# A change to a kernel

A Trainium2 kernel in raw Bass. Each change is traced through the code before it is run; then its result is given, and at the end why.

## The inputs

From the reference program:

~~~python
kernel_name = 'mk_seq_preln_d2_jaxref_r8_a732f0'
~~~

The reference program's inputs, by name, type and shape:

~~~text
L0_attn_resid_pre: float32 [2, 512, 256]
L0_attn_W_Q: float32 [16, 256, 128]
L0_attn_W_K: float32 [16, 256, 128]
L0_attn_W_V: float32 [16, 256, 128]
L0_attn_W_O: float32 [16, 128, 256]
L0_attn_b_Q: float32 [16, 128]
L0_attn_b_K: float32 [16, 128]
L0_attn_b_V: float32 [16, 128]
L0_attn_b_O: float32 [256]
L0_ffn_gate_weight: float32 [16, 256]
L0_ffn_expert_bias: float32 [16]
L0_ffn_gate_proj: float32 [16, 128, 256]
L0_ffn_up_proj: float32 [16, 128, 256]
L0_ffn_down_proj: float32 [16, 256, 128]
L0_ffn_shared_gate: float32 [128, 256]
L0_ffn_shared_up: float32 [128, 256]
L0_ffn_shared_down: float32 [256, 128]
L1_attn_q_w: float32 [256, 256]
L1_attn_k_w: float32 [256, 256]
L1_attn_v_w: float32 [256, 256]
L1_attn_q_b: float32 [256]
L1_attn_k_b: float32 [256]
L1_attn_v_b: float32 [256]
L1_attn_out_w: float32 [256, 256]
L1_attn_out_b: float32 [256]
L1_ffn_gate_w: float32 [16, 256]
L1_ffn_expert_bias: float32 [16]
L1_ffn_w_gate: float32 [16, 128, 256]
L1_ffn_w_up: float32 [16, 128, 256]
L1_ffn_w_down: float32 [16, 256, 128]
L1_ffn_sw_gate: float32 [128, 256]
L1_ffn_sw_up: float32 [128, 256]
L1_ffn_sw_down: float32 [256, 128]
~~~

## The kernel

This version passes the check below. Parts that the changes do not touch are left out, as marked.

~~~python
import itertools
from contextlib import ExitStack
import numpy as np
import concourse.bass as bass
from concourse import mybir
ALU = mybir.AluOpType
ACT = mybir.ActivationFunctionType
AX = mybir.AxisListType
F32 = mybir.dt.float32
F32R = mybir.dt.float32r
BF16 = mybir.dt.bfloat16
P = 128
B, S, D = 2, 512, 256
T = B * S
NT = T // P
QT = S // P
DC = D // P
BANK = 512
LN_EPS = 1e-5
H0, DH0 = 16, 128
N0 = B * H0
SCALE0 = float(1.0 / np.sqrt(DH0))
E, I = 16, 128
TOPK = 4
GROUPS, GROUP_KEEP = 4, 2
GSIZE = E // GROUPS
RENORM_EPS = (1e-20, 0.0)
ROUTE_SCALE = (2.5, 1.0)
BIG = 3.0e38
H1, DH1 = 16, 16
SCALE1 = float(DH1) ** -0.5
PAIRS = H1 // 2
N1 = B * PAIRS
STK = 64
ROWS_S = 3 * DH1
ROWS_M = ROWS_S + 2
PARTS = ((0, 0), (1, 0), (0, 1))
EW_SLOTS = 5
RAW_SLOTS = 3
class Tiles:
    pass
def fp(ap):
    return ap.bitcast(F32)
def build_program(nc, a, out):
    es = ExitStack()
    with es:
        sems = {}
        def sem(name):
            if name not in sems:
                sems[name] = es.enter_context(nc.semaphore(name))
            return sems[name]
        cursor = [(nc.sbuf_base + 31) // 32 * 32]
        def sb(name, shape, dt=F32):
            t = nc.alloc_sbuf_tensor_at(name, shape, dt, offset=cursor[0])
            size = int(np.prod(shape[1:])) * (2 if dt == BF16 else 4)
            cursor[0] += (size + 31) // 32 * 32
            return t
# ... lines 58 to 101 left out
        def ffn_large(r, f):
            r.ew = [sb(f"ew{f}_{p}", [P, EW_SLOTS, 3 * D], F32R) for p in ("hi", "lo")]
            r.cwb = sb(f"cwb{f}", [P, 3, S])
            r.gu = sb(f"gu{f}", [P, 2, S])
            r.guw = sb(f"guw{f}", [P, 2, S])
            r.hid_at = cursor[0]
            r.hid = [sb(f"hid{f}_{p}", [P, 2, S], F32R) for p in ("hi", "lo")]
# ... lines 109 to 133 left out
        ff = [Tiles(), Tiles()]
# ... lines 135 to 173 left out
        ps = es.enter_context(nc.psum_tensor("ps", [P, 8, BANK], F32))
        cw_dram = [nc.dram_tensor(f"cw_dram{k}", (E, T), F32).ap() for k in range(2)]
        stk_dram = [nc.dram_tensor(f"stk_{t}", (N1 * P, S), F32).ap() for t in ("q", "k")]
        def known(v):
            return isinstance(v, int)
        def wait(eng, name, value):
            if not known(value) or value > 0:
                eng.wait_ge(sem(name), value)
        def valid(n, count):
            return not known(n) or 0 <= n < count
# ... lines 184 to 197 left out
        def ln_xn(dve, k, h):
            dve.wait_ge(sem("ln_rstd"), 2 * k + h + 1)
            for t in range(h * QT, (h + 1) * QT):
                dve.tensor_scalar(xn[:, t, :], x[:, t, :], meanvar[:, t, 0:1], rstd[:, t:t + 1],
                                  ALU.subtract, ALU.mult).then_inc(sem("xn"), 1)
        RING_T = ((2, 0), (2, 1), (3, 0))
        def ln_bank(k, h, c):
            if (k, h) in RING_T:
                return BANK_OF["xT", DC * (2 * k + h) + c]
            return {(0, 0): 4, (0, 1): 0, (1, 0): 5, (1, 1): 0, (3, 1): 2}[k, h] + c
        def ln_low(dve, k, h):
            for c in range(DC):
                g = DC * h + c
                dve.wait_ge(sem("xT_hi"), 2 * DC * k + g + 1)
                dve.tensor_tensor(xT_lo[:, c, h * S:(h + 1) * S], ps[:, ln_bank(k, h, c), :],
                                  fp(xT_hi[:, c, h * S:(h + 1) * S]), ALU.subtract).then_inc(sem("xT_lo"), 1)
        def ln_pool(pool, k, halves=(0, 1)):
            if k == 0 and 0 in halves:
                pool.memset(minus_half[:, :], -0.5).then_inc(sem("half"), 1)
                pool.wait_ge(sem("half"), 1)
            for h in halves:
                pool.wait_ge(sem("ln_var"), 2 * k + h + 1)
                pool.tensor_tensor(rstd[:, h * QT:(h + 1) * QT], vareps[:, h * QT:(h + 1) * QT], minus_half[:, h * QT:(h + 1) * QT],
                                   ALU.pow).then_inc(sem("ln_rstd"), 1)
        def ln_pe(pe, k, halves=(0, 1)):
            if k == 0:
                pe.wait_ge(sem("ident"), 16)
            for h in halves:
                for c in range(DC):
                    pe.wait_ge(sem("xn"), k * NT + QT * (h + 1))
                    if (k, h) in RING_T:
                        bank_wait(pe, "xT", DC * (2 * k + h) + c)
                    for t in range(QT):
                        last = pe.transpose(ps[:, ln_bank(k, h, c), t * P:(t + 1) * P],
                                            xn[:, h * QT + t, c * P:(c + 1) * P], ident[:, :])
                    last.then_inc(sem("xT_ps"), 1)
        def ln_act(act, k, halves=(0, 1)):
            for half in halves:
                for c in range(DC):
                    act.wait_ge(sem("xT_ps"), 2 * DC * k + DC * half + c + 1)
                    act.activation(xT_hi[:, c, half * S:(half + 1) * S], ps[:, ln_bank(k, half, c), :], ACT.Copy).then_inc(sem("xT_hi"), 1)
        ROW = [slice(S - P * (qi + 1), S) for qi in range(QT)]
        QORDER = (3, 2, 0, 1)
        SPOT = {3: (4, 0), 2: (3, 0), 0: (3, 3 * P), 1: (2, 0)}
        TSPOT = {0: (7, 0), 1: (3, P), 3: (3, 0), 2: (4, 2 * P)}
        TGROUP = ((0,), (1, 3), (2,))
        def of_tile(n, qi):
            return QT * (n - 1) + QORDER.index(qi) + 1
        def of_pair(n, t):
            return 2 * (n - 1) + t + 1
        def of_group(n, g):
            return len(TGROUP) * (n - 1) + g + 1
# ... lines 250 to 380 left out
        def wv_high(act, i):
            if valid(i + 4, N0):
                n = i + 4
                wait(act, "wv_ld", 16 * (n + 1))
                wait(act, "v_ps", i + 2 - odd())
                act.activation(wv[0][:, slot_of(4), :, odd(), :], wv_raw[:, :, :], ACT.Copy).then_inc(sem("wv_hi"), 1)
        def v_rows(dve, i):
            if valid(pair_head(i), N0):
                n = pair_head(i)
                col = (n % H0 if known(n) else n - batch[0] * H0) * DH0
                wait(dve, "v_ps", halves_by(i))
                wait(dve, "pv", i - odd())
                if known(i) and i in (-2, 2):
                    dve.wait_ge(sem("bv_rows"), 1 if i < 0 else 2)
                dve.tensor_tensor(v0[:, slot_of(2 - odd()), 2 * odd():2 * odd() + 2, :],
                                  ps[:, 2, :].rearrange("p (t d) -> p t d", t=2),
                                  bv_rows[:, bass.ds(col, 2 * DH0)].unsqueeze(1).broadcast_to([P, 2, 2 * DH0]),
                                  ALU.add).then_inc(sem("v0"), 1)
# ... lines 399 to 472 left out
            def head(n):
                return n % H0 if known(n) else n - batch[0] * H0
# ... lines 475 to 496 left out
        def par(ahead):
            return (quarter[0] + ahead) % 2
        def odd():
            return quarter[0] % 2
        def slot_of(ahead):
            return (quarter[0] + ahead) // 2 % 2
        def pair_head(i):
            return i + 2 - odd()
        def halves_by(i):
            return i + 3
# ... lines 507 to 521 left out
        def a0_at_sp(sp, i):
            if i == H0:
                ffn_sp(sp, 0)
            if i == N0 - 3:
                ew_load(sp, 0, RAW_SLOTS)
        def ones_sp(sp, t, g):
            rows = stk_dram[t].rearrange("(b h r) s -> b h r s", b=B, r=STK)
            sp.wait_ge(sem("ones"), 1)
            for h in range(B):
                sp.dma_start(rows[h, g * H1 // 2:(g + 1) * H1 // 2, ROWS_S:STK, :],
                             fp(ones_r[:, :])).then_inc(sem("ones_st"), 16)
        def a0_at_pool(pool, i):
# ... lines 534 to 551 left out
            if N0 - 4 <= i <= N0 - 2:
                pool.wait_ge(sem("rden"), i + 2)
                ew_low(pool, 0, i - (N0 - 4))
            if i == N0 - 2:
                ew_low(pool, 0, 3)
            if i == N0:
                wait_f(pool, 0, "cw", 1)
                ew_low(pool, 0, 4)
                ln_pool(pool, 1, (1,))
                ew_low(pool, 0, 5)
        def warm(pe, count, bank, src):
            for _ in range(count):
                pe.matmul(ps[:, bank, :], src[:, 0:P], src[:, 0:S], start=True, stop=True)
        def bias_rows(pe, k):
            for h in range(8 * k, 8 * k + 8):
                last = pe.transpose(ps[:, BV_BANK[k] + h % 8 // 4, h % 4 * P:(h % 4 + 1) * P],
                                    bqkv0[:, 2, h:h + 1].broadcast_to([P, P]), ident[:, :])
            last.then_inc(sem("bv_ps"), 1)
        def bias_rows_act(act, k):
            act.wait_ge(sem("bv_ps"), k + 1)
            act.activation(bv_rows[:, 8 * k * DH0:8 * (k + 1) * DH0], ps[:, BV_BANK[k]:BV_BANK[k] + 2, :].rearrange("p b s -> p (b s)"),
                           ACT.Copy).then_inc(sem("bv_rows"), 1)
# ... lines 574 to 607 left out
        def a0_at_act(act, i):
            if N0 - 5 <= i < N0 and i != N0 - 2:
                ew_high_act(act, 0, i - (N0 - 5))
            if i == -3:
# ... lines 612 to 679 left out
        BV_BANK = (2, 0)
        routes = {}
        M = E + 1
        ITEMS = [(m, h) for h in range(2) for m in range(M)]
        NI = len(ITEMS)
        ROUTED = list(itertools.accumulate(int(m > 0) for m, _ in ITEMS))
        LAG3 = 9
        LOOP_AT = 4
        SPLIT_AHEAD = 2
        CWB_SLOTS = 3
        SPREAD = (3, 0)
        SPREAD_BANK = (1, 0, 1)
        GU_BANKS = ((5, 6), (4, 7))
        GU_LATE = (2, 3)
        SCORET_BANK = {(0, 0): 2, (0, 1): 1, (1, 0): 7, (1, 1): 1}
        Y_BANK = {(0, 0): (2, 3), (0, 1): (0, 1), (1, 0): (4, 7), (1, 1): (0, 1)}
        CWT_BANK = {(0, 0): 0, (0, 1): 1, (1, 0): 7, (1, 1): 3}
        GATE_UP = slice(0, 2 * D)
        DOWN = slice(2 * D, 3 * D)
        T1_AT, LOGIT_AT, ROUTE_AT, CW1_AT = ((4, 10), (5, 11), (9, 12), (14, 16))
        TANH_ITEMS = (4, 5)
        ROUTE_PARTS = (4, 3)
        PAIR_UNTIL = 20
        PER_LAYER = {"gw_ld": 16, "ebias_ld": 32, "gw_hi": 1, "gw_lo": 1, "score_ps": 2, "score_e": 2, "scoreT_ps": 2, "score_rd": 2, "cw": 2, "cwT_ps": 2, "cwT": 2,
                     "cw_st": 32, "ew_lo": NI, "gate": NI, "up": NI, "silu": NI - TANH_ITEMS[0], "gu": NI, "guw": 2 * E,
                     "hid_hi": NI, "hid_lo": NI, "y": NI}
        PER_LAYER |= {f"ew_ld{k}": 16 * len(range(k, NI, RAW_SLOTS)) for k in range(RAW_SLOTS)}
        PER_LAYER |= {f"cwb_ld{k}": 16 * len(range(k + SPREAD[0], 2 * E, CWB_SLOTS)) for k in range(CWB_SLOTS)}
        def wait_f(eng, f, name, value):
            if value > 0:
                eng.wait_ge(sem(name), value + f * PER_LAYER[name])
        def half_of(t, h):
            return t[:, h * S:(h + 1) * S]
        def ready_f(eng, f, i):
            if ITEMS[i][0] > 0:
                wait_f(eng, f, "guw", ROUTED[i])
            else:
                wait_f(eng, f, "gu", i + 1)
        def downs_at(i):
            if i < LAG3:
                return (i - 3,)
            return (i - 3, i - 2) if i == LAG3 else (i - 2,)
        def gu_pair(f, i):
            if f == 0:
                return GU_BANKS[i % 2 if i < PAIR_UNTIL else 0]
            return GU_LATE if i >= M and i % 2 else GU_BANKS[0]
        def gu_before(f, i):
            same = [p for p in range(i) if gu_pair(f, p) == gu_pair(f, i)]
            return same[-1] + 1 if same else 0
        def ew_load(sp, f, i):
            wait_f(sp, f, "ew_lo", i + 1 - RAW_SLOTS)
            sp.dma_start(ew_raw[:, i % RAW_SLOTS, :], a[f"ew{f}"][ITEMS[i][0]]).then_inc(sem(f"ew_ld{i % RAW_SLOTS}"), 16)
        def ffn_sp(sp, f):
            sp.dma_start(gw_raw[:, :, :], a[f"gw{f}"]).then_inc(sem("gw_ld"), 16)
            sp.dma_start(ebias[:, :], a[f"ebias{f}"].partition_broadcast(P)).then_inc(sem("ebias_ld"), 16)
            sp.dma_start(lower4[:, :], a["lower4"].partition_broadcast(P)).then_inc(sem("ebias_ld"), 16)
            for i in range(RAW_SLOTS):
                ew_load(sp, f, i)
        def ffn_sp_run(sp, f):
            def cwb_load(r):
                h, m = divmod(r, E)
                if r >= SPREAD[f] + CWB_SLOTS:
                    wait_f(sp, f, "guw", r + 1 - CWB_SLOTS)
                sp.dma_start(ff[f].cwb[:, r % CWB_SLOTS, :], cw_dram[f][m, h * S:(h + 1) * S].partition_broadcast(P)
                             ).then_inc(sem(f"cwb_ld{r % CWB_SLOTS}"), 16)
            def cw_store(h):
                wait_f(sp, f, "cwT", h + 1)
                sp.dma_start(half_of(cw_dram[f], h), small.cwT[:, :]).then_inc(sem("cw_st"), 16)
                wait_f(sp, f, "cw_st", 16 * (h + 1))
            for i in range(RAW_SLOTS + (f == 0), 2 * RAW_SLOTS):
                ew_load(sp, f, i)
            cw_store(0)
            for r in range(SPREAD[f], SPREAD[f] + CWB_SLOTS):
                cwb_load(r)
            for i in range(2 * RAW_SLOTS, 3 * RAW_SLOTS - 1):
                ew_load(sp, f, i)
            for i, (m, h) in enumerate(ITEMS):
                if i == CW1_AT[f]:
                    cw_store(1)
                    for r in range(E, ROUTED[i - 1] + 2):
                        cwb_load(r)
                if m > 0 and SPREAD[f] + CWB_SLOTS <= ROUTED[i] + 1 < (E if i < CW1_AT[f] else 2 * E):
                    cwb_load(ROUTED[i] + 1)
                if f == 0:
                    a1_row_sp(sp, i)
                if LOOP_AT <= i + 1 and i + SPLIT_AHEAD + RAW_SLOTS < NI:
                    ew_load(sp, f, i + SPLIT_AHEAD + RAW_SLOTS)
        def logits(pe, f, h):
            pe.wait_ge(sem("xT_lo"), DC * (2 * (2 * f + 1) + h + 1))
            if h == 0:
                wait_f(pe, f, "gw_lo", 1)
            if (f, h) == (1, 0):
                bank_wait(pe, "logits", 0)
            for j in range(3 * DC):
                c, (pw, px) = j // 3, PARTS[j % 3]
                last = pe.matmul(ps[0:E, Y_BANK[f, h][0], :], small.gw[pw][:, c, :], half_of((xT_hi, xT_lo)[px][:, c, :], h),
                                 start=j == 0, stop=j == 3 * DC - 1)
            last.then_inc(sem("score_ps"), 1)
        def score_turn(pe, f, h):
            wait_f(pe, f, "score_e", h + 1)
            if (f, h) == (1, 0):
                bank_wait(pe, "scoreT", 0)
            for t in range(QT):
                last = pe.transpose(ps[:, SCORET_BANK[f, h], t * E:(t + 1) * E], small.sexp[:, t * P:(t + 1) * P], ident[0:E, 0:E])
            last.then_inc(sem("scoreT_ps"), 1)
        def cw_turn(pe, f, h):
            wait_f(pe, f, "cw", h + 1)
            if (f, h) == (0, 0):
                pe.wait_ge(sem("x_add"), 3)
            if (f, h) == (1, 0):
                bank_wait(pe, "cwT", 0)
            for t in range(QT):
                last = pe.transpose(ps[0:E, CWT_BANK[f, h], t * P:(t + 1) * P], small.cw[:, h, t, :], ident[:, :])
            last.then_inc(sem("cwT_ps"), 1)
        def cw_spread(pe, i):
            pe.wait_ge(sem("cwT"), 1)
            pe.wait_ge(sem("x_add"), 4)
            if i == 3:
                pe.wait_ge(sem("guw"), 1)
            r = ROUTED[i] - 1
            pe.matmul(ps[:, SPREAD_BANK[r], :], ident[0:E, r:r + 1].broadcast_to([E, P]), small.cwT[:, :],
                      start=True, stop=True).then_inc(sem("cw_spread"), 1)
        def cw_weighted(dve, i):
            r = ROUTED[i] - 1
            dve.wait_ge(sem("cw_spread"), r + 1)
            dve.wait_ge(sem("gu"), i + 1)
            if i >= 2:
                dve.wait_ge(sem("hid_lo"), i - 1)
            dve.tensor_tensor(ff[0].guw[:, i % 2, :], ff[0].gu[:, i % 2, :], ps[:, SPREAD_BANK[r], :], ALU.mult).then_inc(sem("guw"), 1)
        def gate(pe, f, i):
            m, h = ITEMS[i]
            pe.wait_ge(sem("xT_lo"), DC * (2 * (2 * f + 1) + h + 1))
            wait_f(pe, f, "ew_lo", i + 1)
            silu_done(pe, f, gu_before(f, i))
            if (f, i) == (1, 0):
                pe.wait_ge(sem("max"), TILES)
            if (f, i) == (1, M):
                wait_f(pe, f, "cwT", 2)
            for j in range(3 * DC):
                c, (pw, px) = j // 3, PARTS[j % 3]
                last = pe.matmul(ps[:, gu_pair(f, i)[0], :], ff[f].ew[pw][:, i % EW_SLOTS, c * P:(c + 1) * P],
                                 half_of((xT_hi, xT_lo)[px][:, c, :], h), start=j == 0, stop=j == 3 * DC - 1)
            last.then_inc(sem("gate"), 1)
        def up(pe, f, i):
            m, h = ITEMS[i]
            wait_f(pe, f, "gu", gu_before(f, i))
            for j in range(3 * DC):
                c, (pw, px) = j // 3, PARTS[j % 3]
                last = pe.matmul(ps[:, gu_pair(f, i)[1], :], ff[f].ew[pw][:, i % EW_SLOTS, (DC + c) * P:(DC + c + 1) * P],
                                 half_of((xT_hi, xT_lo)[px][:, c, :], h), start=j == 0, stop=j == 3 * DC - 1)
            last.then_inc(sem("up"), 1)
        def down(pe, f, i):
            m, h = ITEMS[i]
            wait_f(pe, f, "hid_lo", i + 1)
            if m == 0:
                wait_f(pe, f, "score_rd", h + 1)
                wait_f(pe, f, "cwT", h + 1 if (f, h) != (0, 0) else 0)
                if (f, h) == (1, 0):
                    pe.wait_ge(sem("znT"), QUADS - 1)
            for t in range(QT):
                for j, (pw, px) in enumerate(PARTS):
                    last = pe.matmul(ps[:, Y_BANK[f, h][t // 2], t % 2 * D:(t % 2 + 1) * D], ff[f].hid[px][:, i % 2, t * P:(t + 1) * P],
                                     ff[f].ew[pw][:, i % EW_SLOTS, DOWN], start=m == 0 and t % 2 == 0 and j == 0,
                                     stop=m == M - 1 and j == 2, skip_group_check=True)
            last.then_inc(sem("y"), 1)
        def row_pe(pe, f, i):
            if (f, i) == (1, 5):
                a1_last_pv(pe)
            gate(pe, f, i)
            if i == LOGIT_AT[f] + 1:
                score_turn(pe, f, 1)
            if f == 0:
                a1_row_pe(pe, i, 0)
            if (f, i) == (0, 4):
                cw_spread(pe, 3)
            up(pe, f, i)
            if f == 0:
                a1_row_pe(pe, i, 1)
            else:
                a1_tail_pe(pe, i)
            if (f, i) == (0, T1_AT[0]):
                wait_f(pe, f, "guw", 3)
                ln_pe(pe, 1, (1,))
            if i == LOGIT_AT[f]:
                logits(pe, f, 1)
            if i == CW1_AT[f]:
                cw_turn(pe, f, 1)
            for d in downs_at(i):
                down(pe, f, d)
            if (f, i) == (1, T1_AT[1]):
                ln_pe(pe, 3, (1,))
            if (f, i) == (0, ROW_T):
                ln_pe(pe, 2, (0,))
        def ffn_pe(pe, f, start):
            for i in range(start, NI):
                row_pe(pe, f, i)
            down(pe, f, NI - 2)
            if f == 0:
                a1_row_pe(pe, NI, 0)
            down(pe, f, NI - 1)
            if f == 0:
                a1_row_pe(pe, NI, 1)
        def score_exp(act, f, h):
            wait_f(act, f, "score_ps", h + 1)
            if 2 * f + h > 0:
                act.wait_ge(sem("scoreT_ps"), 2 * f + h)
            act.activation(small.sexp[:, :], ps[0:E, Y_BANK[f, h][0], :], ACT.Exp, scale=-1.0).then_inc(sem("score_e"), 1)
        def silu_of(act, f, i):
            wait_f(act, f, "gate", i + 1)
            if i >= 2:
                ready_f(act, f, i - 2)
            if i < TANH_ITEMS[f]:
                act.activation(ff[f].gu[:, i % 2, :], ps[:, gu_pair(f, i)[0], :], ACT.Tanh, scale=0.5).then_inc(sem("tanh"), 1)
            else:
                act.activation(ff[f].gu[:, i % 2, :], ps[:, gu_pair(f, i)[0], :], ACT.Silu).then_inc(sem("silu"), 1)
        def silu_done(eng, f, n):
            if n > TANH_ITEMS[f]:
                wait_f(eng, f, "silu", n - TANH_ITEMS[f])
            elif n > 0:
                eng.wait_ge(sem("gate_half"), TANH_ITEMS[0] * f + n)
        def silu_by_tanh(dve, f, i):
            half = ff[f].gu[:, i % 2, :]
            dve.wait_ge(sem("tanh"), TANH_ITEMS[0] * f + i + 1)
            dve.scalar_tensor_tensor(out=half, in0=half, scalar=1.0, in1=ps[:, gu_pair(f, i)[0], :],
                                     op0=ALU.add, op1=ALU.mult).then_inc(sem("gate_half"), 1)
        def hid_high(act, f, i):
            ready_f(act, f, i)
            wait_f(act, f, "y", i - 1)
            act.activation(ff[f].hid[0][:, i % 2, :], ff[f].guw[:, i % 2, :], ACT.Copy).then_inc(sem("hid_hi"), 1)
        def cw_take(act, f, h):
            wait_f(act, f, "cwT_ps", h + 1)
            if 2 * f + h > 0:
                act.wait_ge(sem("cw_st"), 16 * (2 * f + h))
            act.activation(small.cwT[:, :], ps[0:E, CWT_BANK[f, h], :], ACT.Copy).then_inc(sem("cwT"), 1)
        def ew_high(eng, f, i):
            wait_f(eng, f, f"ew_ld{i % RAW_SLOTS}", 16 * (i // RAW_SLOTS + 1))
            wait_f(eng, f, "y", i + 1 - EW_SLOTS)
        def ew_high_act(act, f, i):
            ew_high(act, f, i)
            act.activation(ff[f].ew[0][:, i % EW_SLOTS, :], ew_raw[:, i % RAW_SLOTS, :], ACT.Copy).then_inc(sem("ew_hi_act"), 1)
        def row_act(act, f, i):
            if (f, i) == (1, TAIL_ZT):
                read_out(act, QUADS - 1)
            if i > LAG3:
                hid_high(act, f, i - 1)
# ... lines 925 to 933 left out
            if i <= LAG3:
                hid_high(act, f, i - 1)
            if i + SPLIT_AHEAD < NI:
                ew_high_act(act, f, i + SPLIT_AHEAD)
            if f == 0:
                a1_row_act(act, i)
            if (f, i) == (1, T1_AT[1]):
                ln_act(act, 3, (1,))
        def ffn_act(act, f, start):
            for i in range(start, NI):
                row_act(act, f, i)
            hid_high(act, f, NI - 1)
            if f == 0:
                a1_row_act(act, NI)
        def ew_low(pool, f, i):
            pool.wait_ge(sem("ew_hi_act"), f * NI + i + 1)
            pool.tensor_tensor(ff[f].ew[1][:, i % EW_SLOTS, :], ew_raw[:, i % RAW_SLOTS, :], fp(ff[f].ew[0][:, i % EW_SLOTS, :]),
                               ALU.subtract).then_inc(sem("ew_lo"), 1)
        def gw_low(pool, f):
            wait_f(pool, f, "gw_hi", 1)
            pool.tensor_tensor(small.gw[1][:, :, :], gw_raw[:, :, :], fp(small.gw[0][:, :, :]), ALU.subtract).then_inc(sem("gw_lo"), 1)
            if f == 0:
                pool.memset(small.runs[:, :, :, :].rearrange("p k t e -> p (k t e)"), 0.0).then_inc(sem("route0"), 1)
        def weighted(pool, f, i):
            if ITEMS[i][0] == 0:
                return
            r = ROUTED[i] - 1
            wait_f(pool, f, f"cwb_ld{r % CWB_SLOTS}", 16 * ((r - SPREAD[f]) // CWB_SLOTS + 1))
            wait_f(pool, f, "gu", i + 1)
            wait_f(pool, f, "hid_lo", i - 1)
            pool.tensor_tensor(ff[f].guw[:, i % 2, :], ff[f].gu[:, i % 2, :], ff[f].cwb[:, r % CWB_SLOTS, :],
                               ALU.mult).then_inc(sem("guw"), 1)
        def row_pool(pool, f, i):
            if (f, i) == (0, ROW_STATS):
                ln_pool(pool, 2, (0,))
            weighted(pool, f, i)
            if i + SPLIT_AHEAD < NI:
                ew_low(pool, f, i + SPLIT_AHEAD)
            if (f, i) == (1, T1_AT[1] - 2):
                ln_pool(pool, 3, (1,))
            if f == 0:
                a1_row_pool(pool, i)
        def ffn_pool(pool, f, start):
            for i in range(start, NI):
                row_pool(pool, f, i)
        def gw_high(dve, f):
            wait_f(dve, f, "gw_ld", 16)
            dve.tensor_copy(small.gw[0][:, :, :], gw_raw[:, :, :]).then_inc(sem("gw_hi"), 1)
        def gated(dve, f, i):
            if i < TANH_ITEMS[f]:
                silu_by_tanh(dve, f, i)
            silu_done(dve, f, i + 1)
            wait_f(dve, f, "up", i + 1)
            dst = ff[f].gu
            if ITEMS[i][0] == 0:
                wait_f(dve, f, "hid_lo", i - 1)
                dst = ff[f].guw
            if i < TANH_ITEMS[f]:
                dve.scalar_tensor_tensor(out=dst[:, i % 2, :], in0=ff[f].gu[:, i % 2, :], scalar=0.5, in1=ps[:, gu_pair(f, i)[1], :],
                                         op0=ALU.mult, op1=ALU.mult).then_inc(sem("gu"), 1)
            else:
                dve.tensor_tensor(dst[:, i % 2, :], ff[f].gu[:, i % 2, :], ps[:, gu_pair(f, i)[1], :], ALU.mult).then_inc(sem("gu"), 1)
        def hid_low(dve, f, i):
            wait_f(dve, f, "hid_hi", i + 1)
            dve.tensor_tensor(ff[f].hid[1][:, i % 2, :], ff[f].guw[:, i % 2, :], fp(ff[f].hid[0][:, i % 2, :]),
                              ALU.subtract).then_inc(sem("hid_lo"), 1)
        def y_to_x(dve, f, h):
            wait_f(dve, f, "y", M * (h + 1))
            for k in range(2):
                t = QT * h + 2 * k
                dve.tensor_tensor(x[:, t:t + 2, :], x[:, t:t + 2, :],
                                  ps[:, Y_BANK[f, h][k], :].rearrange("p (t d) -> p t d", t=2), ALU.add).then_inc(sem("x_add"), 1)
        def row_dve(dve, f, i, route):
            if i == ROW_STATS:
                y_to_x(dve, f, 0)
                if f == 0:
                    ln_stats(dve, 2, 0)
            if f == 0:
                a1_row_dve(dve, i, 0)
            if i > LAG3:
                hid_low(dve, f, i - 1)
            gated(dve, f, i)
            if (f, i) == (0, T1_AT[0]):
                ln_low(dve, 1, 1)
            if f == 1:
                a1_tail_dve(dve, i)
            if i <= LAG3:
                hid_low(dve, f, i - 1)
            if f == 0:
                a1_row_dve(dve, i, 1)
            if ROUTE_AT[f] <= i < ROUTE_AT[f] + ROUTE_PARTS[f]:
                next(route)
            if (f, i) == (1, T1_AT[1] - 1):
                ln_xn(dve, 3, 1)
            if (f, i) == (1, T1_AT[1]):
                ln_low(dve, 3, 1)
            if (f, i) == (0, ROW_T):
                ln_low(dve, 2, 0)
        def ffn_dve(dve, f, route, start):
            for i in range(start, NI):
                row_dve(dve, f, i, route)
            hid_low(dve, f, NI - 1)
            if f == 0:
                a1_row_dve(dve, NI, 0)
            y_to_x(dve, f, 1)
            if f == 0:
                a1_row_dve(dve, NI, 1)
        def ffn_route(dve, f):
            done = [1 - f]
            def then(ins):
                ins.then_inc(sem(f"route{f}"), 1)
                done[0] += 1
            def prev():
                dve.wait_ge(sem(f"route{f}"), done[0])
# ... lines 1048 to 1128 left out
        QUADS = N1 // 2
        HEADS = 4
        TILES = QUADS * HEADS * QT
        STEPS = QUADS * QT
        SLOTS = 6
        LEAD = 7
        WARM_MAX = range(26, 32)
        LOW_DVE = 4
        S_BANKS = 3
        S_BANK = (3, 0, 1)
        PV_BANK = 2
        TAKEN_AT, ZT_AT, ZC_AT = 1, 1, 2
        ZT_TAIL, ZC_TAIL = 2, 3
        ROW_STATS, ROW_T = 19, 20
        ROW_GROUP = {21: ((0, 0), (0, 1)), 22: ((1, 0), (1, 1)), 23: ((2, 0), (2, 1)), 24: ((3, 0),), 25: ((3, 1),)}
        ROW_V = {25: 0, 26: 1}
        ROW_HIGH = {22: 0, 23: 1, 24: 2, 26: 3}
        ROW_LEAD = {27: -7, 28: -6, 29: -5, 30: -4, 31: -3, 32: -2, NI: -1}
        ROW_STACK = {23: 0, 24: 1, 26: 2, 27: 3}
        ROW_LOADS = {25: (0, 4), 29: (4, SLOTS)}
        ROW_BO, ROW_ONE = 27, 8
        STEP_T1 = 3
        STEP_GROUP = {(4, 1): (4, 0), (4, 3): (4, 1), (5, 1): (5, 0), (5, 3): (5, 1), (7, 2): (6, 0), (8, 2): (6, 1),
                      (9, 3): (7, 0), (10, 3): (7, 1)}
        STEP_HIGH = {5: 4, 6: 5, 9: 6, 11: 7}
        STEP_V = {(12, 2): 2, (13, 2): 3}
        STEP_BO = 6
        STEP_Y = {19: (0, 1), 20: (2, 3)}
        STEP_LN, STEP_T0, STEP_LOGIT = 21, 24, 25
        STEP_SPLIT = {21: 0, 22: 1, 23: 2, 27: 3, 28: 4}
        STEP_ITEM = {26: 0, 27: 1, 29: 2, 30: 3, 31: 4}
        STEP_CWT = 28
        TAIL_ZT, TAIL_ZC, TAIL_Y = 5, 6, 7
        def tile_at(n):
            quad, r = divmod(n, HEADS * QT)
            return quad, r // 8 * 2 + r % 2, r % 8 // 2
        def head_rows(quad, j, count):
            pair = 2 * quad + j // 2
            return pair % SLOTS, slice(j % 2 * STK, j % 2 * STK + count)
        def has_tile(k):
            return k + LEAD < TILES // HEADS
        def taken_at(k, j):
            return (k + 3) // QT if j == TAKEN_AT and (k + 3) % QT == 0 and 0 <= k + 3 < STEPS else None
        def zT_at(k, j):
            return k // QT - 1 if j == ZT_AT and k % QT == 1 and k > QT else None
        def zc_at(k, j):
            return k // QT // 2 - 1 if j == ZC_AT and k % QT == 2 and k > QT and k // QT % 2 == 0 else None
        ROW_RING = (2, 3, 4, 7)
        STEP_RING = (4, 5, 6, 7)
        LATE_BANK = {("zT", 5): 4, ("zc", 2): 7, ("zT", 6): 7, ("logits", 0): 4, ("scoreT", 0): 7, ("cwT", 0): 7}
        def bank_order():
            order = []
            def step(k, j):
# ... lines 1182 to 1191 left out
                if (k, j) in STEP_V:
                    order.append(("v", STEP_V[k, j]))
            for i in range(ROW_T, NI + 1):
                for j in range(2):
                    if i in ROW_LEAD:
# ... lines 1197 to 1229 left out
        ORDER, BANK_OF = bank_order()
        DONE_BY = {"max": "max", "taken": "nmT", "zT": "znT", "zc": "zc", "qk": "rs", "v": "v1", "y": "y_add", "xT": "xT_lo",
                   "logits": "score_e", "scoreT": "score_rd", "cwT": "cwT"}
        def bank_wait(eng, kind, n):
            place = ORDER.index((kind, n))
            same = [entry for entry in ORDER[:place] if BANK_OF[entry] == BANK_OF[kind, n]]
            if same:
                kind, n = same[-1]
                eng.wait_ge(sem(DONE_BY[kind]), n + 1 + (2 if kind in ("logits", "scoreT", "cwT") else 0))
        ONES_AT = {4: (0, 0), 5: (0, 1), 6: (1, 0), 7: (1, 1)}
# ... lines 1240 to 1255 left out
        def load(sp, n):
            for t, dst in enumerate((qs, ks)):
                sp.dma_start(fp(dst[:, n % SLOTS, :]), stk_dram[t][n * P:(n + 1) * P, :]).then_inc(sem(f"stage_ld{n % SLOTS}"), 16)
        def maxima(sp, quad):
            sp.wait_ge(sem("nmT"), quad + 1)
            for pair in range(2):
                for part in range(2):
                    sp.dma_start(fp(qs[ROWS_S + part:P:STK, (2 * quad + pair) % SLOTS, :]),
                                 fp(nmT[part * 16 + pair * 8:part * 16 + pair * 8 + 8, quad % 2, :])
                                 ).then_inc(sem(f"nm_st{quad % 2}"), 16)
        def a1_row_sp(sp, i):
# ... lines 1267 to 1272 left out
            if i == TAB1_AT:
                for dst, name in ((cos1, "cos1"), (sin1, "sin1")):
                    sp.dma_start(dst[:, :], a[name]).then_inc(sem("tab1"), 16)
                sp.dma_start(b1[:, :, :], a["b1"]).then_inc(sem("tab1"), 16)
                sp.dma_start(bv1[:, :], a["bv1"].partition_broadcast(P)).then_inc(sem("tab1"), 16)
            if i in ROW_STACK:
                stack(sp, ROW_STACK[i])
            if i in ROW_LOADS:
                sp.wait_ge(sem("stk_st"), 16 * 3 * (2 if ROW_LOADS[i][0] == 0 else 4))
                sp.wait_ge(sem("ones_st"), 16 * 8)
                for n in range(*ROW_LOADS[i]):
                    load(sp, n)
            if i == NI - 1:
                maxima(sp, 0)
        def loads_after(sp, quad):
            sp.wait_ge(sem("st_ps"), HEADS * QT * (quad + 1))
            for n in range(2 * quad + SLOTS, 2 * quad + SLOTS + 2):
                load(sp, n)
# ... lines 1291 to 1310 left out
        def group_pe(pe, g, sw):
# ... lines 1312 to 1316 left out
            if g == 0:
                wait_f(pe, 0, "gu", PAIR_UNTIL)
            for j in range(3 * DC):
                ch, (pw, px) = j // 3, PARTS[j % 3]
# ... lines 1321 to 1323 left out
        def v_pe(pe, v):
            bank_wait(pe, "v", v)
            pe.wait_ge(sem("w1_lo"), 5)
            for t2 in range(2):
                t = 2 * v + t2
                for j in range(3 * DC):
                    ch, (pw, px) = j // 3, PARTS[j % 3]
                    last = pe.matmul(ps[:, BANK_OF["v", v], t2 * D:(t2 + 1) * D], (xT_hi, xT_lo)[px][:, ch, t * P:(t + 1) * P],
                                     w1[pw][:, 4, ch, :], start=j == 0, stop=j == 3 * DC - 1)
            last.then_inc(sem("v1_ps"), 1)
        def maximum_pe(pe, n):
            quad, j, qi = tile_at(n)
            slot, rows = head_rows(quad, j, ROWS_S)
            if n % 8 == 0:
                pe.wait_ge(sem(f"stage_ld{slot}"), 32 * ((2 * quad + j // 2) // SLOTS + 1))
            bank_wait(pe, "max", n)
            if n in WARM_MAX:
                warm(pe, 2, BANK_OF["max", n], xT_hi[:, 0, :])
            pe.matmul(ps[:, BANK_OF["max", n], :], qs[rows, slot, qi * P:(qi + 1) * P], ks[rows, slot, :],
                      start=True, stop=True).then_inc(sem("s1"), 1)
        def taken_pe(pe, quad):
            pe.wait_ge(sem("nm_lo"), quad + 1)
            bank_wait(pe, "taken", quad)
            pe.transpose(ps[0:2 * HEADS * QT, BANK_OF["taken", quad], 0:P], fp(nm_s[:, quad % 2, :]), ident[:, :]
                         ).then_inc(sem("nmT_ps"), 1)
        def zT_pe(pe, quad):
            pe.wait_ge(sem("zst"), quad + 1)
            if quad < QUADS - 1:
                bank_wait(pe, "zT", quad)
            bank = BANK_OF["zT", quad] if quad < QUADS - 1 else ZT_TAIL
            for i in range(QT):
                last = pe.transpose(ps[:, bank, i * P:(i + 1) * P], zst[:, quad % 2, i * P:(i + 1) * P], ident[:, :])
            last.then_inc(sem("zT"), 1)
        def zc_pe(pe, ch):
            pe.wait_ge(sem("znT"), 2 * ch + 2)
            if ch < B * DC - 1:
                bank_wait(pe, "zc", ch)
            bank = BANK_OF["zc", ch] if ch < B * DC - 1 else ZC_TAIL
            for i in range(QT):
                last = pe.transpose(ps[:, bank, i * P:(i + 1) * P], znT[:, i, :, :].rearrange("p a b -> p (a b)"), ident[:, :])
            last.then_inc(sem("zcT"), 1)
# ... lines 1365 to 1377 left out
        def a1_row_pe(pe, i, part):
            if part == 1:
                for g, sw in ROW_GROUP.get(i, ()):
                    group_pe(pe, g, sw)
                if i in ROW_V:
                    v_pe(pe, ROW_V[i])
            if i in ROW_LEAD:
                for j in (0, 1) if part == 0 else (2, 3):
                    slot_pe(pe, ROW_LEAD[i], j)
        def y_pe(pe, t, bank, col):
            for ch in range(DC):
                last = pe.matmul(ps[:, bank, col:col + D], zc[:, t // QT * DC + ch, t % QT * P:(t % QT + 1) * P], w1_raw[:, 5, ch, :],
                                 start=ch == 0 and col == 0, stop=ch == DC - 1, skip_group_check=True)
            last.then_inc(sem("y1"), 1)
        def pv_pe(pe, s, j):
            quad, kt = divmod(s, QT)
            if s == 0 and j == 0:
                pe.wait_ge(sem("max"), HEADS * LEAD)
            if kt == 0 and j == 0:
                pe.wait_ge(sem("vx_one"), quad // QT + 1)
                wait(pe, "zst", quad)
                pe.wait_ge(sem("v1"), quad // QT * 2 + 2)
            pe.wait_ge(sem("e1"), HEADS * s + j + 1)
            pe.matmul(ps[2 * DH1 * j:2 * DH1 * (j + 1), PV_BANK, :], vx[quad // QT][:, kt, HEADS * (quad % QT) + j, :],
                      e1[:, s % 2 * HEADS + j, :], start=kt == 0, stop=kt == QT - 1, skip_group_check=True).then_inc(sem("pv1"), 1)
        def a1_last_pv(pe):
            for j in range(HEADS):
                pv_pe(pe, STEPS - 1, j)
        def a1_tail_pe(pe, i):
            if i == TAIL_ZT:
                pe.wait_ge(sem("e1"), HEADS * STEPS)
                zT_pe(pe, QUADS - 1)
            if i == TAIL_ZC:
                zc_pe(pe, B * DC - 1)
            if i == TAIL_Y:
                pe.wait_ge(sem("zc"), B * DC)
                for t in range(QT):
                    y_pe(pe, QT + t, t // 2, t % 2 * D)
        def a1_pe(pe):
            def scores(n):
                s, j = divmod(n, HEADS)
                quad, kt = divmod(s, QT)
                slot_at, rows = head_rows(quad, j, ROWS_M)
                if kt == 0 and j == 0:
                    pe.wait_ge(sem(f"nm_st{quad % 2}"), 64 * (quad // 2 + 1))
                if n == 0:
# ... lines 1424 to 1431 left out
            for s in range(STEPS):
# ... lines 1433 to 1436 left out
                for j in range(HEADS):
# ... lines 1438 to 1442 left out
                    if (s, j) == (STEP_LOGIT + 1, 0):
                        score_turn(pe, 1, 0)
                    if item is not None and j == 0:
                        gate(pe, 1, item)
                    if item is not None and j == 2:
                        up(pe, 1, item)
                for n, t in enumerate(STEP_Y.get(s, ())):
# ... lines 1450 to 1462 left out
        def high(act, g):
            t, mt, h = GROUPS1[g]
            act.wait_ge(sem("rr"), g + 1)
            if g == 4:
                act.wait_ge(sem("stk_st"), 16 * 3 * 4)
            act.activation(qk1[0][:, t, mt, :], rr[:, g % 2, :], ACT.Copy).then_inc(sem("qk1_hi"), 1)
        def take(act, quad):
            act.wait_ge(sem("nmT_ps"), quad + 1)
            wait(act, f"nm_st{quad % 2}", 64 * (quad // 2))
            act.activation(nmT[:, quad % 2, :], ps[0:2 * HEADS * QT, BANK_OF["taken", quad], 0:P], ACT.Copy).then_inc(sem("nmT"), 1)
        def chunk(act, ch):
            act.wait_ge(sem("zcT"), ch + 1)
            act.activation(zc[:, ch, :], ps[:, BANK_OF["zc", ch] if ch < B * DC - 1 else ZC_TAIL, :], ACT.Copy).then_inc(sem("zc"), 1)
        def read_out(act, quad):
            act.wait_ge(sem("pv1"), HEADS * QT * (quad + 1))
            wait(act, "zT", quad - 1)
            act.activation(zst[:, quad % 2, :], ps[:, PV_BANK, :], ACT.Copy).then_inc(sem("zst"), 1)
        def w1_high(act, part):
            act.wait_ge(sem(f"w1_ld{part // 2}"), 32)
            act.activation(w1[0][:, part, :, :], w1_raw[:, part, :, :], ACT.Copy).then_inc(sem("w1_hi"), 1)
        def w1_low(dve, part):
            dve.wait_ge(sem("w1_hi"), part + 1)
            dve.tensor_tensor(w1[1][:, part, :, :], w1_raw[:, part, :, :], fp(w1[0][:, part, :, :]),
                              ALU.subtract).then_inc(sem("w1_lo"), 1)
        def a1_row_act(act, i):
            if i in W1_AT:
                w1_high(act, W1_AT[i])
            if i == ROW_T:
                ln_act(act, 2, (0,))
            if i in ROW_HIGH:
                high(act, ROW_HIGH[i])
            if i in ROW_LEAD and taken_at(ROW_LEAD[i], TAKEN_AT) is not None:
                take(act, taken_at(ROW_LEAD[i], TAKEN_AT))
        def a1_tail_act(act, i):
            if i == TAIL_ZC:
                chunk(act, B * DC - 1)
        def a1_act(act):
            for s in range(STEPS):
                for j in range(HEADS):
# ... lines 1502 to 1504 left out
                    act.activation(e1[:, s % 2 * HEADS + j, :], ps[:, S_BANK[n % S_BANKS], :], ACT.Exp, scale=SCALE1).then_inc(sem("e1"), 1)
                    if j == 1 and s % QT == 0 and s > 0:
                        read_out(act, s // QT - 1)
                if taken_at(s, TAKEN_AT) is not None:
# ... lines 1509 to 1535 left out
        def low(eng, g):
            t, mt, h = GROUPS1[g]
            eng.wait_ge(sem("qk1_hi"), g + 1)
            eng.tensor_tensor(qk1[1][:, t, mt, :], rr[:, g % 2, :], fp(qk1[0][:, t, mt, :]),
                              ALU.subtract).then_inc(sem("qk1_lo_dve" if g < LOW_DVE else "qk1_lo_pool"), 1)
        def rotated(pool, g):
            pool.wait_ge(sem("rs"), 2 * (g + 1))
            wait(pool, "qk1_hi", g - 1)
            if g - 2 < LOW_DVE:
                wait(pool, "qk1_lo_dve", g - 1)
            else:
                wait(pool, "qk1_lo_pool", g - 1 - LOW_DVE)
            pool.tensor_tensor(rr[:, g % 2, :], rc[:, g % 2, :], rs[:, g % 2, :], ALU.add).then_inc(sem("rr"), 1)
        def x_bias(pool, h):
            pool.wait_ge(sem("xn"), 2 * NT + QT * (h + 1))
            pool.tensor_tensor(x[:, h * QT:(h + 1) * QT, :], x[:, h * QT:(h + 1) * QT, :],
                               bo_row[:, 1, :].unsqueeze(1).broadcast_to([P, QT, D]), ALU.add).then_inc(sem("x_bo"), 1)
        def a1_row_pool(pool, i):
            if i == ROW_ONE:
                for h in range(B):
                    if h == 0:
                        pool.memset(vx[h][:, :, :, DH1:2 * DH1], 1.0).then_inc(sem("vx_one"), 1)
            if i in ROW_GROUP and ROW_GROUP[i][-1][1] == 1:
                rotated(pool, ROW_GROUP[i][-1][0])
            if i == ROW_BO:
                x_bias(pool, 0)
        def a1_pool(pool):
            ln_pool(pool, 2, (1,))
            ln_xn(pool, 2, 1)
            pool.memset(vx[1][:, :, :, DH1:2 * DH1], 1.0).then_inc(sem("vx_one"), 1)
            for g in range(4, 8):
                rotated(pool, g)
                low(pool, g)
                if g == 5:
                    x_bias(pool, 1)
            ln_pool(pool, 3, (0,))
            ln_xn(pool, 3, 0)
            gw_low(pool, 1)
            for i in range(3):
                ew_low(pool, 1, i)
            for i in range(3, 5):
                ew_low(pool, 1, i)
            for i in range(1, 5):
                weighted(pool, 1, i)
                if i in (2, 4):
                    ew_low(pool, 1, 4 + i // 2)
        def group_dve(dve, g, sw):
            t, mt, h = GROUPS1[g]
            dst, table = ((rc, cos1), (rs, sin1))[sw]
            dve.wait_ge(sem("qk1_ps"), 2 * g + sw + 1)
            wait(dve, "rr", g - 1)
            if (g, sw) == (0, 0):
                dve.wait_ge(sem("tab1"), 16 * 4)
            dve.scalar_tensor_tensor(out=dst[:, g % 2, :], in0=ps[:, BANK_OF["qk", 2 * g + sw], :],
                                     scalar=b1[:, 2 * t + sw, mt:mt + 1], in1=table[:, :],
                                     op0=ALU.add, op1=ALU.mult).then_inc(sem("rs"), 1)
        def v_dve(dve, v):
            dve.wait_ge(sem("v1_ps"), v + 1)
            dve.tensor_tensor(vx[v // 2][:, v % 2 * 2:v % 2 * 2 + 2, :, 0:DH1],
                              ps[:, BANK_OF["v", v], :].rearrange("p (t h d) -> p t h d", t=2, h=H1),
                              bv1[:, :].rearrange("p (h d) -> p h d", h=H1).unsqueeze(1).broadcast_to([P, 2, H1, DH1]),
                              ALU.add).then_inc(sem("v1"), 1)
        def maximum_dve(dve, n):
# ... lines 1599 to 1603 left out
            if n % (HEADS * QT) == HEADS * QT - 1:
# ... lines 1605 to 1608 left out
                dve.tensor_tensor(nm_s[:, quad % 2, 16:32], nm1[:, quad % 2, :], fp(nm_s[:, quad % 2, 0:16]),
                                  ALU.subtract).then_inc(sem("nm_lo"), 1)
        def normal(dve, quad):
            zt = ps[:, BANK_OF["zT", quad] if quad < QUADS - 1 else ZT_TAIL, :].rearrange("p (i j d) -> p i j d", i=QT, j=HEADS)
            dve.wait_ge(sem("zT"), quad + 1)
            dve.reciprocal(rd[:, :, :], zt[:, :, :, DH1]).then_inc(sem("rd"), 1)
            dve.wait_ge(sem("rd"), quad + 1)
            wait(dve, "zcT", quad // 2)
            dve.tensor_tensor(znT[:, :, quad % 2, :].rearrange("p i (j d) -> p i j d", j=HEADS), zt[:, :, :, 0:DH1],
                              rd[:, :, :].unsqueeze(3).broadcast_to([P, QT, HEADS, DH1]), ALU.mult).then_inc(sem("znT"), 1)
        def slot_dve(dve, k, j):
            if has_tile(k):
                maximum_dve(dve, HEADS * (k + LEAD) + j)
            if zT_at(k, j) is not None:
                normal(dve, zT_at(k, j))
            if (k, j) in STEP_GROUP:
                group_dve(dve, *STEP_GROUP[k, j])
            if (k, j) in STEP_V:
                v_dve(dve, STEP_V[k, j])
        def a1_row_dve(dve, i, part):
            if part == 0 and i == ROW_T:
                ln_xn(dve, 2, 0)
            if part == 1:
# ... lines 1632 to 1642 left out
        def a1_tail_dve(dve, i):
            if i == TAIL_ZT:
                normal(dve, QUADS - 1)
            if i == TAIL_Y + 1:
                ln_stats(dve, 3, 1)
            if i == TAIL_Y:
                for k in range(2):
                    t = QT + 2 * k
                    dve.wait_ge(sem("x_bo"), B)
                    dve.wait_ge(sem("y1"), t + 2)
                    dve.tensor_tensor(x[:, t:t + 2, :], x[:, t:t + 2, :],
                                      ps[:, k, :].rearrange("p (t d) -> p t d", t=2), ALU.add).then_inc(sem("x_add"), 1)
        def a1_dve(dve):
            def y_add(t, bank):
                dve.wait_ge(sem("y1"), t + 1)
                dve.tensor_tensor(x[:, t, :], x[:, t, :], ps[:, bank, 0:D], ALU.add).then_inc(sem("y_add"), 1)
                if t % 2 == 1:
                    dve.wait_ge(sem("y_add"), t + 1)
                    dve.sem_inc(sem("x_add"), 1)
# ... lines 1662 to 1693 left out
        def _(sp):
            def x_load(h):
                sp.dma_start(x[:, h * QT:(h + 1) * QT, :], a["x"].rearrange("(t p) d -> p t d", p=P)[:, h * QT:(h + 1) * QT, :]
                             ).then_inc(sem(f"x_ld{h}"), 16)
# ... lines 1698 to 1701 left out
            for k in range(2):
                sp.dma_start(bo_in[:, k, :], a[f"bo{k}"]).then_inc(sem("tab0"), 16)
            for dst, name in ((cos0, "cos0"), (sin0, "sin0")):
                sp.dma_start(dst[:, :], a[name]).then_inc(sem("tab0"), 16)
            sp.dma_start(bqkv0[:, :, :], a["bqkv0"]).then_inc(sem("tab0"), 16)
            a0_steps(sp, a0_sp, a0_at_sp, -3)
# ... lines 1708 to 1732 left out
        def _(act):
            a0_steps(act, a0_act, a0_at_act)
            ffn_act(act, 0, LOOP_AT)
            a1_act(act)
            ffn_act(act, 1, LOOP_AT + 1)
        @block.vector
        def _(dve):
            dve.memset(ones_r[:, :].bitcast(F32), 1.0).then_inc(sem("ones"), 1)
            ln_stats(dve, 0, 0)
            ln_xn(dve, 0, 0)
            ln_low(dve, 0, 0)
            a0_steps(dve, a0_dve, a0_at_dve)
            ffn_dve(dve, 0, routes[0], LOOP_AT)
            a1_dve(dve)
            ffn_dve(dve, 1, routes[1], LOOP_AT + 1)
        @block.gpsimd
        def _(pool):
            ln_pool(pool, 0, (0,))
            a0_steps(pool, a0_pool, a0_at_pool)
            ffn_pool(pool, 0, LOOP_AT)
            a1_pool(pool)
            ffn_pool(pool, 1, LOOP_AT + 1)
def _rope_tables():
    pos = np.arange(S, dtype=np.float32)
    inv0 = (1.0 / np.float32(10000.0) ** (np.arange(0, DH0, 2, dtype=np.float32) / np.float32(DH0))).astype(np.float32)
    f0 = (pos[None, :] * inv0[:, None]).astype(np.float32)
    cos0, sin0 = np.repeat(np.cos(f0), 2, 0), np.repeat(np.sin(f0), 2, 0)
    sin0[0::2] *= -1.0
    inv1 = (1.0 / np.float32(10000.0) ** (np.arange(0, DH1, 2, dtype=np.float32) / np.float32(DH1))).astype(np.float32)
    f1 = (pos[None, :] * inv1[:, None]).astype(np.float32)
    cos1 = np.tile(np.concatenate([np.cos(f1), np.cos(f1)]), (P // DH1, 1))
    sin1 = np.tile(np.concatenate([-np.sin(f1), np.sin(f1)]), (P // DH1, 1))
    return cos0, sin0, cos1, sin1
def _layout(i):
    def chunks(m):
        return m.reshape(-1, P, m.shape[-1]).transpose(1, 0, 2)
# ... lines 1769 to 1771 left out
    def heads(wt):
        return wt.reshape(H0, DC, P, DH0).transpose(0, 2, 1, 3)
# ... lines 1774 to 1777 left out
    d["bqkv0"] = np.tile(bias.transpose(2, 0, 1), (1, 1, B))
# ... lines 1779 to 1798 left out
def kernel(**inputs):
    import concourse.bacc as bacc
    from concourse.bass_utils import run_bass_kernel_spmd
    nc = bacc.Bacc("TRN2", target_bir_lowering=False, num_devices=1)
    arrays = {f"in_{k}": v for k, v in _layout(inputs).items()}
    aps = {k[3:]: nc.dram_tensor(k, v.shape, mybir.dt.from_np(v.dtype), kind="ExternalInput").ap() for k, v in arrays.items()}
    out = nc.dram_tensor("out", (T, D), F32, kind="ExternalOutput").ap()
    build_program(nc, aps, out)
    r = run_bass_kernel_spmd(nc, [arrays], core_ids=[0])
    return r.results[0]["out"].reshape(B, S, D)
~~~

## The check

Each version is built for the chip and then run in the instruction-level simulator with its race detector on. The run must end, and the outputs must be finite and agree with the reference within bounds. A version can fail by a data race, a semaphore race, a deadlock, NaN or inf, wrong values, a read of memory that it has not written, or a refusal by the build. The simulator fills memory that was never written with NaN and refuses most reads of bytes that still belong to an earlier tile.

## Change 1, to the kernel above

~~~diff
--- before.py
+++ after.py
@@ -711,7 +711,7 @@
         def half_of(t, h):
             return t[:, h * S:(h + 1) * S]
         def ready_f(eng, f, i):
-            if ITEMS[i][0] > 0:
+            if ITEMS[i][0] > 0 and i < TANH_ITEMS[f]:
                 wait_f(eng, f, "guw", ROUTED[i])
             else:
                 wait_f(eng, f, "gu", i + 1)
@@ -841,6 +841,8 @@
                     last = pe.matmul(ps[:, Y_BANK[f, h][t // 2], t % 2 * D:(t % 2 + 1) * D], ff[f].hid[px][:, i % 2, t * P:(t + 1) * P],
                                      ff[f].ew[pw][:, i % EW_SLOTS, DOWN], start=m == 0 and t % 2 == 0 and j == 0,
                                      stop=m == M - 1 and j == 2, skip_group_check=True)
+                if (f, i, t) == (1, NI - 1, 1):
+                    last.then_inc(sem("y_half"), 1)
             last.then_inc(sem("y"), 1)
         def row_pe(pe, f, i):
             if (f, i) == (1, 5):
@@ -959,9 +961,16 @@
                 return
             r = ROUTED[i] - 1
             wait_f(pool, f, f"cwb_ld{r % CWB_SLOTS}", 16 * ((r - SPREAD[f]) // CWB_SLOTS + 1))
-            wait_f(pool, f, "gu", i + 1)
-            wait_f(pool, f, "hid_lo", i - 1)
-            pool.tensor_tensor(ff[f].guw[:, i % 2, :], ff[f].gu[:, i % 2, :], ff[f].cwb[:, r % CWB_SLOTS, :],
+            dst = ff[f].gu
+            if i < TANH_ITEMS[f]:
+                wait_f(pool, f, "gu", i + 1)
+                wait_f(pool, f, "hid_lo", i - 1)
+                dst = ff[f].guw
+            else:
+                if r == SPREAD[f] > 0:
+                    wait_f(pool, f, "guw", r)
+                silu_done(pool, f, i + 1)
+            pool.tensor_tensor(dst[:, i % 2, :], ff[f].gu[:, i % 2, :], ff[f].cwb[:, r % CWB_SLOTS, :],
                                ALU.mult).then_inc(sem("guw"), 1)
         def row_pool(pool, f, i):
             if (f, i) == (0, ROW_STATS):
@@ -985,9 +994,11 @@
             silu_done(dve, f, i + 1)
             wait_f(dve, f, "up", i + 1)
             dst = ff[f].gu
-            if ITEMS[i][0] == 0:
+            if ITEMS[i][0] == 0 or i >= TANH_ITEMS[f]:
                 wait_f(dve, f, "hid_lo", i - 1)
                 dst = ff[f].guw
+            if ITEMS[i][0] > 0 and i >= TANH_ITEMS[f]:
+                wait_f(dve, f, "guw", ROUTED[i])
             if i < TANH_ITEMS[f]:
                 dve.scalar_tensor_tensor(out=dst[:, i % 2, :], in0=ff[f].gu[:, i % 2, :], scalar=0.5, in1=ps[:, gu_pair(f, i)[1], :],
                                          op0=ALU.mult, op1=ALU.mult).then_inc(sem("gu"), 1)
@@ -998,9 +1009,12 @@
             dve.tensor_tensor(ff[f].hid[1][:, i % 2, :], ff[f].guw[:, i % 2, :], fp(ff[f].hid[0][:, i % 2, :]),
                               ALU.subtract).then_inc(sem("hid_lo"), 1)
         def y_to_x(dve, f, h):
-            wait_f(dve, f, "y", M * (h + 1))
             for k in range(2):
                 t = QT * h + 2 * k
+                if (f, h, k) == (1, 1, 0):
+                    dve.wait_ge(sem("y_half"), 1)
+                else:
+                    wait_f(dve, f, "y", M * (h + 1))
                 dve.tensor_tensor(x[:, t:t + 2, :], x[:, t:t + 2, :],
                                   ps[:, Y_BANK[f, h][k], :].rearrange("p (t d) -> p t d", t=2), ALU.add).then_inc(sem("x_add"), 1)
         def row_dve(dve, f, i, route):
@@ -1568,12 +1582,12 @@
                 low(pool, g)
                 if g == 5:
                     x_bias(pool, 1)
+            ew_low(pool, 1, 0)
             ln_pool(pool, 3, (0,))
             ln_xn(pool, 3, 0)
             gw_low(pool, 1)
-            for i in range(3):
-                ew_low(pool, 1, i)
-            for i in range(3, 5):
+            pool.wait_ge(sem("nm_lo"), QUADS)
+            for i in range(1, 5):
                 ew_low(pool, 1, i)
             for i in range(1, 5):
                 weighted(pool, 1, i)
~~~

### Trace

1. The hunks in order.
 - `ready_f`: routed items at or past `TANH_ITEMS[f]` (4 for f=0, 5 for f=1) now wait on `gu`, not `guw`.
 - `down`: a new `y_half` increment after the t=1 matmuls of item 33, f=1.
 - `weighted`: late items multiply `gu` in place after silu, with an extra `guw` wait at r=3 for f=0.
 - `gated`: late routed items wait for `hid_lo` and `guw`, and write `guw`.
 - `y_to_x`: the wait moves into the loop, and (1,1,0) waits for `y_half`.
 - `a1_pool`: `ew_low(1,0)` moves earlier, and a wait `nm_lo >= QUADS` is put before `ew_low(1,1..4)`.

2. The late-item chain, middle trip f=0, i=8 (slot 0, ROUTED=8, r=7).
 - ScalarE `silu_of` writes `gu[0]` and raises `silu` to 5.
 - Pool waits `silu_done(pool, 0, 9)`, which is silu >= 5, and `cwb_ld1 >= 32`; it rewrites `gu[0]` and raises `guw` to 8.
 - VectorE waits up 9, hid_lo 7, guw 8; it writes `guw[0]` and raises `gu` to 9.
 - `hid_high(8)` waits gu >= 9, and `hid_low` waits hid_hi 9.
 Every read follows its writer by a semaphore. The product is silu·cw·up, the same factors in a new order.

3. Can the next silu overwrite `gu[0]` too early? `silu_of(10)` calls `ready_f(8)`, now gu >= 9. That increment sits on the VectorE instruction which read the slot and itself waited for Pool's rewrite, so both accesses are done. At the seam for f=0, `silu_of(4)` and `silu_of(5)` wait guw 2 and 3, and `silu_of(6)` waits gu 5. For f=1, `silu_of(5)` and `silu_of(6)` wait guw 3 and 4 above the base of 32, since items 3 and 4 are tanh items, and `silu_of(7)` waits gu 6. All three cases match the branch in `weighted`.

4. `guw[i%2]` overwrite: `gated(i)` waits `hid_lo` i-1, so `hid_low(i-2)` has finished, and it waited for `hid_hi(i-2)`. Both readers of the slot are covered. For f=1, i=6 this also covers Pool's earlier tanh write of `guw[0]` for item 4.

5. Two engines raise `guw` in f=0: VectorE's `cw_weighted` for r=0..2, then Pool from r=3. Pool formerly followed VectorE through `gu`. Could r=3 now overtake r=2? `if r == SPREAD[f] > 0: wait_f(pool, f, "guw", r)` requires guw >= 3 first. Hence `ln_pe`'s wait for guw 3 still means three VectorE products. For f=1 SPREAD is 0 and all increments come from Pool. That closes the ambiguity.

6. Does VectorE reach `cw_weighted(3)` before `gated(4)`? Its call is not printed. `row_dve` at row 4 runs `gated`, then `ln_low(1,1)`, which needs PE's `ln_pe` after guw 3; no printed call lies between, so the old order already put `cw_weighted(3)` before the row loop. The same reasoning puts `hid_low(2)` before `hid_low(3)` of row 4, hence before `gated(4)`.

7. Does VectorE's new wait close a cycle? `gated(4)` needs hid_lo 3, then hid_hi 3, then y 1, which is `down(0)`, due before row 4 by `downs_at`. `gated(9)` needs `hid_low(7)` from VectorE row 8, then y 6, `down(5)` in PE row 8, before `up(9)`. At row 10, `hid_low(9)` needs y 8, `down(7)` in row 9. In f=1, `gated(5)` needs hid_lo 4, then y 2, `down(1)`; row 5 issues `down(2)`, so that one is earlier. Pool's `weighted(i)` comes after `ew_low(i+1)`, which needs only the previous ScalarE row. Nothing loops back.

8. Pool rows with other work: row 19 `ln_pool` needs `ln_stats`, which VectorE issues before `gated(19)`. Row 8 of f=1 has `ln_pool(3,(1,))` after `weighted(8)`, while its statistics follow `gated(8)`; that agrees. Rows 21 to 25 run `rotated` after `weighted(i)`, and VectorE's part 1 follows `gated(i)`.

9. SP supplies `cwb`. `cwb_load(r)` waits guw r-2, now raised once the earlier read of the slot is complete, so slot reuse holds. For r=6 it needs guw 4, Pool's r=3. At item 18, r=16, the load needs guw 14, and the item order still supplies it. Could `stack` on SP at row 23 stall the load for item 26, made in SP row 24, while VectorE needs it? `stack` and the rest of `a1_row_dve` are left out; printed `high(0)` comes at row 22, well before row 26. No printed line makes a cycle.

10. Item 17 (m=0) skips Pool and the `guw` wait; it reads `gu[1]` after silu, writes `guw[1]` after hid_lo 16, and `silu_of(19)` waits gu 18. The last item 33 has ROUTED 32, so `guw` reaches 32 per layer, as `PER_LAYER` says.

11. `y_half`: `last` at t=1 is the j=2 matmul into bank `Y_BANK[1,1][0]` = 0, columns 256 to 511. The Trainium skill's TensorE page says MATMULs complete in program order, so the increment covers t=0 and all earlier experts too. VectorE then reads bank 0 while TensorE writes t=2,3 into bank 1: the PSUM page forbids the same bank and quadrant, and these are different banks. k=1 still waits for y. The increment happens once and the threshold is 1. The store that follows is left out, but `x_add` is still raised in order by completed adds.

12. `a1_pool`: does `ew_low(1,0)` before `ln_pool(3,(0,))` block? It needs `ew_hi_act` NI+1, ScalarE step 21 by `STEP_SPLIT`, with y wait 1-5 skipped; the layer-norm work it delays is first needed by `STEP_T0` = 24. The ew1 addresses are in left-out lines; ScalarE's split is still waited for, and no printed line shows an overlay of its lo slot 0.

13. `nm_lo >= 8`: quad 7's last tile is n=127 at k=24. Item 0 starts at step 26 and needs only ew_lo 1. `ew_low(1,1..4)` therefore wait until about step 24, while `gw_low` and `ln_xn` precede the wait. `ew_load(1,4)` lies in `ffn_sp_run`, whose range for f=1 starts at 3. `a1_sp` is left out; the last maxima need q/k loads and row maxima, not later weights. `nm_lo` has only VectorE increments, and 8 is reached.

14. Operands: Pool touches only SBUF (`gu`, `cwb`), never PSUM; the tensor shapes are [P, S] throughout, as before.

15. The riskiest new access is Pool's in-place rewrite of `gu`. It is closed by `silu_done(pool, f, i + 1)` before it and `wait_f(dve, f, "guw", ROUTED[i])` after it. Left-out step code keeps some doubt about a hang. No fault follows from the printed lines, so the forecast is a pass.

Verdict before the run: it passes the check (chance of passing: 88 in 100).

### Result

The version passed the check. It also gave the right result on a Trainium2 chip.

## Why change 1 passed

A near version failed with a semaphore race:

~~~text
SemaphoreRace: Pool (I-12523) increments semaphore 126:guw from 3 to 4 and is not ordered after PE (I-3277)'s wait for it >= 3, which can be met by DVE (I-10808) (incremented it to 3) and also by this update: on hardware the wait may pass after either.
~~~

From that version to this one:

~~~diff
--- before.py
+++ after.py
@@ -968,4 +968,6 @@
                 dst = ff[f].guw
             else:
+                if r == SPREAD[f] > 0:
+                    wait_f(pool, f, "guw", r)
                 silu_done(pool, f, i + 1)
             pool.tensor_tensor(dst[:, i % 2, :], ff[f].gu[:, i % 2, :], ff[f].cwb[:, r % CWB_SLOTS, :],
~~~

The weak point is the handover of `guw` in layer 0. VectorE's `cw_weighted` makes increments 1 to 3 and Pool's `weighted` makes the fourth, for item 4 (r=3). Before the change Pool waited there for `gu` 5, raised by VectorE's `gated(4)`.

The near version drops that wait and has there, beside the `cwb_ld0` wait, only `silu_done(pool, 0, 5)`, which is `silu` 1. `silu_of(4)` itself waits through `ready_f(2)` for `guw` 2 only, so nothing put Pool's increment behind VectorE's third.

The near version lacks exactly `if r == SPREAD[f] > 0: wait_f(pool, f, "guw", r)`. Its message names Pool's 3-to-4 increment, VectorE's increment to 3 and a PE wait for 3, likely `wait_f(pe, f, "guw", 3)` in `row_pe`. With the line, Pool can increment only once `guw` is 3, so VectorE's three increments alone can meet that wait. Layer 1 has `SPREAD` 0 and every printed increment there is Pool's.

The rule comes from the message: an increment that could also meet a wait must be ordered after that wait or, as in the repair, after the increments that the wait is meant for.

The in-place `gu` rewrite holds by `silu_done` before it and VectorE's wait `guw >= ROUTED[i]` after it.

The trace in hindsight. The forecast was right. Step 5 decided it, naming r=3 overtaking r=2 and the line that stops it.

Step 6 has a gap: "before `hid_low(3)` of row 4, hence before `gated(4)`" does not follow, since `row_dve` runs `gated(4)` before `hid_low(3)` at row 4. The order itself rests on left-out lines.

Steps 9, 12 and 13 also rested partly on left-out code (`stack`, step code, ew1 addresses, `a1_sp`). The pass settles their doubts about a hang or an overlay for the simulated run, and the chip run gave the right result. Step 8 is slightly off: row 24 has only group (3, 0), so it runs no `rotated`; rows 21, 22, 23 and 25 do, which does not change its conclusion. The recounted numbers in steps 2, 3, 7 and 13 agree with the code.

To carry over. When an edit drops a wait before an increment on a semaphore that two engines raise in turn, check that the second engine's first increment still cannot come before the first engine's last one, wherever another engine waits for that value.
